# A change to a kernel

A Trainium2 kernel in raw Bass. Each change is traced through the code before it is run; then its result is given, and at the end why.

## The inputs

From the reference program:

~~~python
kernel_name = 'mk_vit_tower_postln_d1_tok_img768_r4_eac02f'
~~~

The reference program's inputs, by name, type and shape:

~~~text
x: float32 [16, 96, 96, 3]
L0_tok_W: float32 [768, 192]
L0_tok_b: float32 [192]
L0_attn_w_qkv: float32 [2304, 192]
L0_attn_w_out: float32 [192, 768]
L0_attn_b_out: float32 [192]
L0_attn_scale: float32 [12]
L0_ffn_Wr: float32 [192, 8]
L0_ffn_br: float32 [8]
L0_ffn_Wgu: float32 [8, 192, 384]
L0_ffn_bgu: float32 [8, 384]
L0_ffn_Wd: float32 [8, 192, 192]
L0_ffn_bd: float32 [8, 192]
~~~

## The kernel

This version passes the check below. Parts that the changes do not touch are left out, as marked.

~~~python
import math
import concourse.bass as bass
from concourse import mybir
from contextlib import ExitStack
D = 192
DA, DB = 128, 64
PD, NC = 768, 6
B, SEQ = 16, 36
T = B * SEQ
TH = T // 2
H, DH = 12, 64
NP = H // 2
E, FI = 8, 192
NPAIR = E // 2
NT = 3 * NPAIR
IMG = 3
GRP = IMG * SEQ
SIZES = [GRP] * (B // IMG) + [SEQ * (B % IMG)] * (B % IMG > 0)
OFFS = [GRP * g for g in range(len(SIZES))]
NG = len(SIZES)
NU = 2 * NG
BANK = 512
HB = 3
LN_EPS, NORM_EPS = 1e-5, 1e-8
ALPHA, LIMIT = 1.702, 7.0
MASKED = -2.0 ** 126
C_TOKB, C_BOUT, C_SCALE, C_BR, C_BGU, C_IOTA, C_WR, C_BD = 0, 2, 4, 10, 18, 42, 50, 66
C_SMALL = C_BD + D
TD = 96
NACT = 6
XW = T + D
def vit_layer(nc, xw, w_qkv_a, w_qkv_b, w_out, w_gu_a, w_gu_b, w_down, small, out):
    f32, f32r, bf16, u32 = mybir.dt.float32, mybir.dt.float32r, mybir.dt.bfloat16, mybir.dt.uint32
    ALU = mybir.AluOpType
    ACT = mybir.ActivationFunctionType
    X = mybir.AxisListType.X
    ctx = ExitStack()
    with ctx:
        def sb(name, shape, dt=f32):
            return ctx.enter_context(nc.sbuf_tensor(name, shape, dt))
        def sem(name):
            return ctx.enter_context(nc.semaphore(name))
        def f(ap):
            return ap.bitcast(f32)
# ... lines 45 to 58 left out
        V = sb("V", [128, NG, PD])
        Pr = sb("Pr", [128, 2, 6 * GRP])
        PT = sb("PT", [128, 2, 6 * GRP])
        oT = sb("oT", [128, 2, NP, GRP])
        h1 = sb("h1", [128, 2, 256])
        h1T = sb("h1T", [128, 2, T])
        w2T = sb("w2T", [40, T], f32r)
        glu = sb("glu", [128, 4, TH])
        upw = sb("upw", [128, 4, TH])
        acts = sb("acts", [128, NACT, TH])
        zT = sb("zT", [128, 2, TH])
        res = sb("res", [128, 6, D])
        ident = sb("ident", [128, 128])
        fold = sb("fold", [128, 128])
        minus_r = sb("minus_r", [128, 128], f32r)
        onehot_f = sb("onehot_f", [40, E * 128])
        onehot = sb("onehot", [40, E * 128], f32r)
        bd_hi = sb("bd_hi", [40, D], f32r)
        bd_lo = sb("bd_lo", [40, D], f32r)
        filler = sb("filler", [128, BANK], bf16)
        mask_lf = sb("mask_lf", [128, GRP])
        mask_rf = sb("mask_rf", [128, HB * GRP])
        mask_l = sb("mask_l", [128, GRP], bf16)
        mask_r = sb("mask_r", [128, HB * GRP], bf16)
        inv_scale = sb("inv_scale", [128, NP])
        bup1 = sb("bup1", [128, NT])
        half = sb("half", [128, 1])
# ... lines 86 to 90 left out
        mv = sb("mv", [128, 2])
        var_e = sb("var_e", [128, 1])
        rstd = sb("rstd", [128, 1])
# ... lines 94 to 99 left out
        ps = ctx.enter_context(nc.psum_tensor("ps", [128, 8, BANK], f32))
        def halves(bank):
            return ps[:, bank:bank + 2, 0:TH]
        def two(ap):
            return ap.rearrange("p (a n) -> p a n", a=2)
        s_x = [sem(f"s_x{i}") for i in range(NC)]
        s_wq = [sem(f"s_wq{i}") for i in range(6)]
        s_wg = [sem(f"s_wg{i}") for i in range(NPAIR)]
        s_wd = [sem(f"s_wd{i}") for i in range(2)]
        (s_small, s_wo, s_dup, s_out) = [sem(n) for n in ("s_small", "s_wo", "s_dup", "s_out")]
        (s_filler, s_fill, s_sel, s_const, s_smprep, s_bdhi, s_tok, s_hta, s_htd, s_hb,
         s_qk, s_sq, s_raw, s_ss, s_fold, s_rt1, s_eps, s_rec, s_r, s_v, s_vev, s_qn, s_kn0, s_kn,
         s_s, s_mx, s_sub, s_e, s_sum, s_rinv, s_p, s_pt, s_ptev, s_pv, s_oev, s_op,
         s_st, s_mv, s_ve, s_rstd, s_h1, s_ht, s_h1T, s_lgm, s_lg, s_top, s_gap, s_ti, s_idx, s_egap,
         s_rs, s_p1, s_sel0, s_sel1, s_w2, s_wt, s_whi, s_wlo,
         s_gm, s_um, s_bm, s_g, s_glu, s_u, s_b, s_act, s_dn, s_z, s_zt,
         s_zst, s_zmv, s_zve, s_zrstd, s_res) = [
            sem(n) for n in (
                "s_filler s_fill s_sel s_const s_smprep s_bdhi s_tok s_hta s_htd s_hb "
                "s_qk s_sq s_raw s_ss s_fold s_rt1 s_eps s_rec s_r s_v s_vev s_qn s_kn0 s_kn "
                "s_s s_mx s_sub s_e s_sum s_rinv s_p s_pt s_ptev s_pv s_oev s_op "
                "s_st s_mv s_ve s_rstd s_h1 s_ht s_h1T s_lgm s_lg s_top s_gap s_ti s_idx s_egap "
                "s_rs s_p1 s_sel0 s_sel1 s_w2 s_wt s_whi s_wlo "
                "s_gm s_um s_bm s_g s_glu s_u s_b s_act s_dn s_z s_zt "
                "s_zst s_zmv s_zve s_zrstd s_res").split()]
        uses = [("qk", m) for m in range(10)] + [("sum", 0), ("qk", 10), ("qk", 11), ("v", 0), ("v", 1), ("sum", 1)]
        uses += [("v", g) for g in range(2, NG)]
        slot = {use: 2 * (n % 4) for n, use in enumerate(uses)}
        def slot_read(use):
            n = uses.index(use)
            if n < 4:
                return None
            kind, j = uses[n - 4]
            return {"qk": s_raw, "sum": s_rt1, "v": s_vev}[kind], j + 1
        def s_bank(u):
            return 2 * (u % 2)
        O_BANK, W_COL = 6, HB * GRP
        L_BANK, HT_COL, LG_COL = 7, D, D + 2 * GRP
        ACC = 6
        def place(n):
            return n if n < Z0_AT else n + 1
        Z0_AT = NT + 4
        def e_bank(n):
            return 3 * (place(n) % 2)
        def z_bank(a):
            return 3 * ((Z0_AT if a == 0 else 2 * NT + 1) % 2)
        block = ctx.enter_context(nc.Block())
        @block.sync
        def _(sp):
            for c in range(NC):
                sp.dma_start(xs[:, c], xw[c]).then_inc(s_x[c], 16)
                if c == 0:
                    sp.dma_start(sm[:, :], small).then_inc(s_small, 16)
            for s in range(3):
                sp.dma_start(wqa[:, s], w_qkv_a[s]).then_inc(s_wq[2 * s], 16)
                sp.dma_start(wqb[0:64, s], w_qkv_b[s]).then_inc(s_wq[2 * s + 1], 16)
                sp.dma_start(wqb[64:128, s], w_qkv_b[s]).then_inc(s_wq[2 * s + 1], 16)
            sp.wait_ge(s_hta, 2)
            sp.dma_start(hT[64:128, 1, 0:TH], hT[0:64, 1, 0:TH]).then_inc(s_dup, 16)
            sp.wait_ge(s_htd, 2)
            sp.dma_start(hT[0:64, 1, TH:T], hT[64:128, 1, TH:T]).then_inc(s_dup, 16)
            sp.dma_start(wout[:, :, :], w_out).then_inc(s_wo, 16)
            for s in range(NPAIR):
                sp.dma_start(wga[:, s], w_gu_a[s]).then_inc(s_wg[s], 16)
                sp.dma_start(wgb[:, s], w_gu_b[s]).then_inc(s_wg[s], 16)
            for s in range(2):
                sp.dma_start(wd[:, 6 * s:6 * s + 6], w_down[s]).then_inc(s_wd[s], 16)
            for j in range(6):
                sp.wait_ge(s_res, j + 1)
                sp.dma_start(out[TD * j:TD * j + TD, :], res[0:TD, j, :]).then_inc(s_out, 16)
            sp.wait_ge(s_out, 16 * 6)
        @block.gpsimd
        def _(pool):
            nc.gpsimd.memset(filler[:, :], 0.0).then_inc(s_filler, 1)
            for t, value in ((ident[:, :], 0.0), (fold[:, :], 0.0), (onehot_f[:, :], 0.0), (mask_lf[:, :], 0.0),
                             (half[:, :], -0.5), (euler[:, :], math.e), (w2[:, :], 0.0), (mask_rf[:, :], MASKED)):
                nc.gpsimd.memset(t, value).then_inc(s_fill, 1)
            pool.wait_ge(s_fill, 8)
            def fill(ap, base, pattern, value, n):
                pool.wait_ge(s_sel, n)
                nc.gpsimd.affine_select(out=ap, in_=ap, compare_op=ALU.not_equal, fill=value, base=base,
                                        pattern=pattern, channel_multiplier=1).then_inc(s_sel, 1)
            nc.gpsimd.affine_select(out=ident[:, :], in_=ident[:, :], compare_op=ALU.not_equal, fill=1.0, base=0,
                                    pattern=[[-1, 128]], channel_multiplier=1).then_inc(s_sel, 1)
            fold3 = fold[:, :].rearrange("p (a n) -> p a n", a=2)
            fill(fold3, 0, [[0, 2], [-1, 64]], 1.0, 1)
            fill(fold3, -64, [[0, 2], [-1, 64]], 1.0, 2)
            fill(mask_lf[:, :].rearrange("p (a n) -> p a n", a=IMG), 0, [[-1, IMG], [0, SEQ]], 1.0, 3)
            fill(mask_rf[:, :].rearrange("p (h a n) -> p h a n", h=HB, a=IMG), 0, [[0, HB], [-1, IMG], [0, SEQ]], 0.0, 4)
            onehot3 = onehot_f[:, :].rearrange("p (e n) -> p e n", e=E)
            fill(onehot3, 0, [[-1, E], [0, 128]], 1.0, 5)
            fill(onehot3, -32, [[-1, E], [0, 128]], 1.0, 6)
            for m in (1, 2, 3, 4, 5, 7, 8, 9, 10, 11):
                t = m // NP
                pool.wait_ge(s_sq, m + 1)
                if m % NP > 1:
                    pool.wait_ge(s_ss, m - 1 - t)
                nc.gpsimd.tensor_tensor(ss[:, t], ss[:, t], sq[:, m % 3], ALU.add).then_inc(s_ss, 1)
            def k_norm(g):
                n, o = SIZES[g], OFFS[g]
                kk = qk[:, NP:2 * NP, o:o + n]
                if g == 1:
                    pool.wait_ge(s_r, 2)
                    pool.wait_ge(s_raw, 12)
                nc.gpsimd.tensor_tensor(kk, kk, rnorm[:, 1:2, o:o + n].to_broadcast([128, NP, n]),
                                        ALU.mult).then_inc(s_kn, 1)
            def probs(u):
                n = SIZES[u // 2]
                pool.wait_ge(s_rinv, u + 1)
                pp = Pr[0:n, u % 2, 0:6 * n].rearrange("p (h j) -> p h j", h=6)
                nc.gpsimd.tensor_tensor(pp, pp, rinv[0:n, u % 2, :].unsqueeze(2).to_broadcast([n, 6, n]),
                                        ALU.mult).then_inc(s_p, 1)
            def root(g, n, ve, done):
                pool.wait_ge(ve, g + 1)
                nc.gpsimd.tensor_tensor(rstd[0:n, :], var_e[0:n, :], half[0:n, :], ALU.pow).then_inc(done, 1)
            def gap_exp(g):
                n = SIZES[g]
                pool.wait_ge(s_gap, g + 1)
                nc.gpsimd.tensor_tensor(rt[0:n, 3:4], euler[0:n, :], rt[0:n, 2:3], ALU.pow).then_inc(s_egap, 1)
            k_norm(1)
            for k in range(0, 18):
                if k < NU:
                    probs(k)
                if k >= 3 and k % 2 == 1 and k // 2 - 1 < NG:
                    root(k // 2 - 1, SIZES[k // 2 - 1], s_ve, s_rstd)
                if k % 2 == 0 and 2 + k // 2 < NG:
                    k_norm(2 + k // 2)
                if k >= 4 and k % 2 == 0 and k // 2 - 2 < NG:
                    gap_exp(k // 2 - 2)
            for j in range(6):
                root(j, TD, s_zve, s_zrstd)
        @block.scalar
        def _(act):
            act.wait_ge(s_small, 16)
            nc.scalar.activation(bd_hi[:, :], sm[0:40, C_BD:C_SMALL], ACT.Copy).then_inc(s_bdhi, 1)
            act.wait_ge(s_tok, 1)
            nc.scalar.activation(hT[:, 0, 0:TH], ps[:, 4, 0:TH], ACT.Identity,
                                 bias=sm[:, C_TOKB:C_TOKB + 1]).then_inc(s_hta, 1)
            act.wait_ge(s_tok, 3)
            nc.scalar.activation(hT[0:64, 1, 0:TH], ps[0:64, 6, 0:TH], ACT.Identity,
                                 bias=sm[0:64, C_TOKB + 1:C_TOKB + 2]).then_inc(s_hta, 1)
            def square(m):
                act.wait_ge(s_qk, m + 1)
                if m % NP >= 4:
                    act.wait_ge(s_ss, m - 3 - m // NP)
                elif m >= NP and m % NP >= 1:
                    act.wait_ge(s_ss, 5)
                dst = ss[:, m // NP] if m % NP == 0 else sq[:, m % 3]
                nc.scalar.activation(two(dst), halves(slot["qk", m]), ACT.Square).then_inc(s_sq, 1)
            def root1(t):
                act.wait_ge(s_fold, t + 1)
                nc.scalar.activation(two(rnorm[:, t]), halves(slot["sum", t]), ACT.Sqrt).then_inc(s_rt1, 1)
            def root2(t):
                act.wait_ge(s_rec, t + 1)
                nc.scalar.activation(rnorm[:, t], rnorm[:, t], ACT.Sqrt).then_inc(s_r, 1)
            def h_bias(t):
                if t == 0:
                    act.wait_ge(s_hta, 2)
                    act.wait_ge(s_htd, 2)
                    act.wait_ge(s_dup, 32)
                nc.scalar.activation(hb[:, t], hT[:, t], ACT.Identity,
                                     bias=sm[:, C_BOUT + t:C_BOUT + t + 1]).then_inc(s_hb, 1)
            def v_evac(g):
                n = SIZES[g]
                act.wait_ge(s_v, g + 1)
                nc.scalar.activation(V[0:n, g].rearrange("p (a n) -> p a n", a=2),
                                     ps[0:n, slot["v", g]:slot["v", g] + 2, 0:PD // 2], ACT.Copy).then_inc(s_vev, 1)
            for m in range(10):
                square(m)
# ... lines 269 to 278 left out
            for g in range(2, NG):
                v_evac(g)
            def exps(u):
                n = SIZES[u // 2]
                act.wait_ge(s_sub, u + 1)
                if u >= 2:
                    act.wait_ge(s_pt, u - 1)
                b = s_bank(u)
                nc.scalar.activation(Pr[0:n, u % 2, 0:6 * n].rearrange("p (b n) -> p b n", b=2),
                                     ps[0:n, b:b + 2, 0:HB * n], ACT.Exp).then_inc(s_e, 1)
            def pt_evac(u):
                n = SIZES[u // 2]
                act.wait_ge(s_pt, u + 1)
                if u >= 2:
                    act.wait_ge(s_pv, u - 1)
                nc.scalar.activation(PT[0:n, u % 2, 0:6 * n].rearrange("p (b n) -> p b n", b=2),
                                     ps[0:n, 4:6, 0:HB * n], ACT.Copy).then_inc(s_ptev, 1)
            def o_evac(u):
                g, j = divmod(u, 2)
                n = SIZES[g]
                act.wait_ge(s_pv, u + 1)
                if g >= 2:
                    act.wait_ge(s_op, g - 1)
                nc.scalar.activation(oT[:, g % 2, 3 * j:3 * j + 3, 0:n],
                                     ps[:, O_BANK, 0:HB * n].rearrange("p (m n) -> p m n", m=3), ACT.Copy)\
                    .then_inc(s_oev, 1)
            def h1_evac(g):
                n, o = SIZES[g], OFFS[g]
                act.wait_ge(s_ht, g + 1)
                nc.scalar.activation(h1T[:, 0:2, o:o + n],
                                     ps[:, L_BANK, HT_COL:HT_COL + 2 * n].rearrange("p (k n) -> p k n", k=2),
                                     ACT.Copy).then_inc(s_h1T, 1)
            def w_hi(g):
                n, o = SIZES[g], OFFS[g]
                act.wait_ge(s_wt, g + 1)
                nc.scalar.activation(w2T[:, o:o + n], ps[0:40, O_BANK, W_COL:W_COL + n], ACT.Copy).then_inc(s_whi, 1)
            def expert(n):
                act.wait_ge(s_g, n + 1)
                nc.scalar.activation(glu[:, n % 4], glu[:, n % 4], ACT.Gelu_apprx_sigmoid).then_inc(s_glu, 1)
            for k in range(0, 20):
                if 2 <= k < NU + 2:
                    o_evac(k - 2)
                if k >= 4 and k % 2 == 0 and k // 2 - 2 < NG:
                    h1_evac(k // 2 - 2)
                if k < NU:
                    exps(k)
                if 1 <= k < NU + 1:
                    pt_evac(k - 1)
                if k >= 5 and k % 2 == 1 and k // 2 - 2 < NG:
                    w_hi(k // 2 - 2)
            for n in range(2 * NT):
                expert(n)
        @block.vector
        def _(dve):
            dve.wait_ge(s_small, 16)
            nc.vector.reciprocal(inv_scale[:, :], sm[:, C_SCALE:C_SCALE + NP]).then_inc(s_smprep, 1)
            nc.vector.tensor_scalar_add(bup1[:, :], sm[:, C_BGU:C_BGU + 2 * NT].rearrange(
                "p (s u k) -> p s u k", s=NPAIR, u=2)[:, :, 1], 1.0).then_inc(s_smprep, 1)
            dve.wait_ge(s_bdhi, 1)
            nc.vector.tensor_tensor(bd_lo[:, :], sm[0:40, C_BD:C_SMALL], f(bd_hi[:, :]),
                                    ALU.subtract).then_inc(s_smprep, 1)
            dve.wait_ge(s_sel, 7)
            nc.vector.tensor_scalar(minus_r[:, :], ident[:, :], -1.0, None, ALU.mult)
            nc.vector.tensor_copy(onehot[:, :], onehot_f[:, :])
            nc.vector.tensor_copy(mask_l[:, :], mask_lf[:, :])
# ... lines 344 to 351 left out
            def raw(m):
                dve.wait_ge(s_sq, m + 1)
                if m < NP:
                    nc.vector.tensor_scalar(two(qk[:, m]), halves(slot["qk", m]), inv_scale[:, m:m + 1], None,
                                            ALU.mult).then_inc(s_raw, 1)
                else:
                    nc.vector.tensor_copy(two(qk[:, m]), halves(slot["qk", m])).then_inc(s_raw, 1)
            def reciprocal(t):
                dve.wait_ge(s_rt1, t + 1)
                nc.vector.tensor_scalar_add(rnorm[:, t], rnorm[:, t], NORM_EPS).then_inc(s_eps, 1)
                dve.wait_ge(s_eps, t + 1)
                nc.vector.reciprocal(rnorm[:, t], rnorm[:, t]).then_inc(s_rec, 1)
            def q_norm(g):
                n, o = SIZES[g], OFFS[g]
                qq = qk[:, 0:NP, o:o + n]
                if g == 0:
                    dve.wait_ge(s_r, 1)
                    dve.wait_ge(s_raw, NP)
                nc.vector.tensor_tensor(qq, qq, rnorm[:, 0:1, o:o + n].to_broadcast([128, NP, n]),
                                        ALU.mult).then_inc(s_qn, 1)
            def first_k():
                kk = qk[:, NP:2 * NP, 0:GRP]
                dve.wait_ge(s_r, 2)
                dve.wait_ge(s_raw, 12)
                nc.vector.tensor_tensor(kk, kk, rnorm[:, 1:2, 0:GRP].to_broadcast([128, NP, GRP]),
                                        ALU.mult).then_inc(s_kn0, 1)
            dve.wait_ge(s_smprep, 3)
            for m in range(11):
# ... lines 380 to 385 left out
            first_k()
            def row_max(u):
                n = SIZES[u // 2]
                dve.wait_ge(s_s, u + 1)
                if u >= 2:
                    dve.wait_ge(s_sub, u - 1)
                b = s_bank(u)
                nc.vector.reduce_max(mx_r[0:n, u % 2, :].rearrange("p (b h) -> p b h", b=2),
                                     ps[0:n, b:b + 2, 0:HB * n].rearrange("p b (h j) -> p b h j", h=HB),
                                     X).then_inc(s_mx, 1)
            def sum_recip(u):
                n = SIZES[u // 2]
                dve.wait_ge(s_e, u + 1)
                nc.vector.reduce_sum(psum_e[0:n, u % 2, :], Pr[0:n, u % 2, 0:6 * n].rearrange("p (h j) -> p h j", h=6),
                                     X).then_inc(s_sum, 1)
                dve.wait_ge(s_sum, u + 1)
                if u >= 2:
                    dve.wait_ge(s_p, u - 1)
                nc.vector.reciprocal(rinv[0:n, u % 2, :], psum_e[0:n, u % 2, :]).then_inc(s_rinv, 1)
            def statistics(g, src, st_done, mv_done, ve_done):
                n = src.shape[0]
                nc.vector.bn_stats(stats[0:n, :], src).then_inc(st_done, 1)
                dve.wait_ge(st_done, g + 1)
                nc.vector.bn_aggr(mv[0:n, :], stats[0:n, :]).then_inc(mv_done, 1)
                dve.wait_ge(mv_done, g + 1)
                nc.vector.tensor_scalar_add(var_e[0:n, :], mv[0:n, 1:2], LN_EPS).then_inc(ve_done, 1)
            def ln1_stats(g):
                n = SIZES[g]
                dve.wait_ge(s_op, g + 1)
                if g >= 1:
                    dve.wait_ge(s_h1, g)
                statistics(g, ps[0:n, L_BANK, 0:D], s_st, s_mv, s_ve)
            def ln1(g):
                n = SIZES[g]
                dve.wait_ge(s_rstd, g + 1)
                if g >= 2:
                    dve.wait_ge(s_ht, g - 1)
                nc.vector.tensor_scalar(h1[0:n, g % 2, 0:D], ps[0:n, L_BANK, 0:D], mv[0:n, 0:1], rstd[0:n, 0:1],
                                        ALU.subtract, ALU.mult).then_inc(s_h1, 1)
            def router_top(g):
                n = SIZES[g]
                dve.wait_ge(s_lgm, g + 1)
                nc.vector.tensor_tensor(lg[0:n, :], ps[0:n, L_BANK, LG_COL:LG_COL + 8], sm[0:n, C_BR:C_BR + 8],
                                        ALU.add).then_inc(s_lg, 1)
                dve.wait_ge(s_lg, g + 1)
                nc.vector.max(top[0:n, :], lg[0:n, :]).then_inc(s_top, 1)
                dve.wait_ge(s_top, g + 1)
                nc.vector.tensor_tensor(rt[0:n, 2:3], top[0:n, 1:2], top[0:n, 0:1], ALU.subtract).then_inc(s_gap, 1)
                nc.vector.max_index(top_i[0:n, :], top[0:n, :], lg[0:n, :]).then_inc(s_ti, 1)
                dve.wait_ge(s_ti, g + 1)
                nc.vector.tensor_copy(rt[0:n, 0:2], top_i[0:n, 0:2]).then_inc(s_idx, 1)
            def router_weights(g):
                n = SIZES[g]
                iota = sm[0:n, C_IOTA:C_IOTA + 8]
                dve.wait_ge(s_egap, g + 1)
                nc.vector.tensor_scalar_add(rt[0:n, 6:7], rt[0:n, 3:4], 1.0).then_inc(s_rs, 1)
                dve.wait_ge(s_idx, g + 1)
                nc.vector.tensor_scalar(sel[0:n, 0], iota, rt[0:n, 1:2], rt[0:n, 3:4], ALU.is_equal,
                                        ALU.mult).then_inc(s_sel0, 1)
                dve.wait_ge(s_rs, g + 1)
                nc.vector.reciprocal(rt[0:n, 4:5], rt[0:n, 6:7]).then_inc(s_p1, 1)
                dve.wait_ge(s_sel0, g + 1)
                nc.vector.scalar_tensor_tensor(out=sel[0:n, 1], in0=iota, scalar=rt[0:n, 0:1], in1=sel[0:n, 0],
                                               op0=ALU.is_equal, op1=ALU.add).then_inc(s_sel1, 1)
                dve.wait_ge(s_sel1, g + 1)
                dve.wait_ge(s_p1, g + 1)
                if g >= 1:
                    dve.wait_ge(s_wt, g)
                nc.vector.tensor_scalar(w2[0:n, :].rearrange("p (a e) -> p a e", a=2)[:, :, 0:8],
                                        sel[0:n, 1:2, :].to_broadcast([n, 2, 8]), rt[0:n, 4:5], None,
                                        ALU.mult).then_inc(s_w2, 1)
            def w_lo(g):
                n, o = SIZES[g], OFFS[g]
                dve.wait_ge(s_whi, g + 1)
                nc.vector.tensor_tensor(w2T[32:40, o:o + n], ps[32:40, O_BANK, W_COL:W_COL + n],
                                        f(w2T[32:40, o:o + n]), ALU.subtract).then_inc(s_wlo, 1)
            def expert_in(n):
                c = n % NT
                s, k = divmod(c, 3)
                cg = C_BGU + 6 * s + k
                b = e_bank(n)
                dve.wait_ge(s_gm, n + 1)
                if n >= 4:
                    dve.wait_ge(s_act, n - 3)
                nc.vector.tensor_scalar(glu[:, n % 4], ps[:, b, 0:TH], sm[:, cg:cg + 1], LIMIT,
                                        ALU.add, ALU.min).then_inc(s_g, 1)
                dve.wait_ge(s_um, n + 1)
                nc.vector.tensor_scalar(upw[:, n % 4], ps[:, b + 1, 0:TH], bup1[:, c:c + 1], LIMIT + 1,
                                        ALU.add, ALU.min).then_inc(s_u, 1)
                if n >= 1:
                    expert_act(n - 1)
                dve.wait_ge(s_bm, n + 1)
                dve.wait_ge(s_u, n + 1)
                nc.vector.scalar_tensor_tensor(out=upw[:, n % 4], in0=upw[:, n % 4], scalar=1.0 - LIMIT,
                                               in1=ps[:, b + 2, 0:TH], op0=ALU.max, op1=ALU.mult).then_inc(s_b, 1)
            def expert_act(n):
                dve.wait_ge(s_glu, n + 1)
                dve.wait_ge(s_b, n + 1)
                if n >= NACT:
                    dve.wait_ge(s_dn, n - NACT + 1)
                nc.vector.tensor_tensor(acts[:, n % NACT], upw[:, n % 4], glu[:, n % 4], ALU.mult).then_inc(s_act, 1)
            def z_sum(a):
                cols = slice(TH * a, TH * a + TH)
                dve.wait_ge(s_dn, NT * (a + 1))
                if a == 1:
                    dve.wait_ge(s_zt, 1)
                nc.vector.tensor_tensor(zT[:, 0], ps[:, ACC, 0:TH], h1T[:, 0, cols], ALU.add).then_inc(s_z, 1)
                nc.vector.scalar_tensor_tensor(out=zT[:, 1], in0=h1T[:, 1, cols], scalar=0.5, in1=ps[:, ACC + 1, 0:TH],
                                               op0=ALU.mult, op1=ALU.add).then_inc(s_z, 1)
            def ln2(j):
                a, i = divmod(j, 3)
                tile = ps[0:TD, z_bank(a) + i // 2, D * (i % 2):D * (i % 2) + D]
                dve.wait_ge(s_zt, a + 1)
                if j >= 1:
                    dve.wait_ge(s_res, j)
                statistics(j, tile, s_zst, s_zmv, s_zve)
                dve.wait_ge(s_zrstd, j + 1)
                nc.vector.tensor_scalar(res[0:TD, j, :], tile, mv[0:TD, 0:1], rstd[0:TD, 0:1],
                                        ALU.subtract, ALU.mult).then_inc(s_res, 1)
            for k in range(0, 20):
                if k < NU:
                    row_max(k)
                if k >= 3 and k % 2 == 1 and k // 2 - 1 < NG:
                    ln1_stats(k // 2 - 1)
                if k >= 4 and k % 2 == 0 and k // 2 - 2 < NG:
                    router_top(k // 2 - 2)
                if k < NU:
                    sum_recip(k)
                if k >= 3 and k % 2 == 1 and k // 2 - 1 < NG:
                    ln1(k // 2 - 1)
                if k >= 5 and k % 2 == 1 and k // 2 - 2 < NG:
                    w_lo(k // 2 - 2)
                if k >= 4 and k % 2 == 0 and k // 2 - 2 < NG:
                    router_weights(k // 2 - 2)
                if k % 2 == 0 and 2 + k // 2 < NG:
                    q_norm(2 + k // 2)
            for n in range(2 * NT):
                expert_in(n)
                if n == NT + 2:
                    z_sum(0)
                if n == NT + 4:
                    for j in range(3):
                        ln2(j)
            expert_act(2 * NT - 1)
            z_sum(1)
            for j in range(3, 6):
                ln2(j)
        @block.tensor
        def _(pe):
            mm = nc.tensor.matmul
            def keep_warm(n):
                for _ in range(n):
                    mm(ps[:, 3, :], filler[:, 0:128], filler[:, :], start=True, stop=True)
            pe.wait_ge(s_filler, 1)
            keep_warm(14)
            for c in range(NC):
                pe.wait_ge(s_x[c], 16)
                first, last = c == 0, c == NC - 1
                for a in range(2):
# ... lines 545 to 552 left out
            def qk_unit(m):
# ... lines 554 to 560 left out
                for a in range(2):
                    if m == 0:
                        pe.wait_ge(s_htd if a else s_hta, 1)
                    mm(ps[:, b + a, 0:TH], wqa[:, s, cols], hT[:, 0, TH * a:TH * a + TH], start=True, stop=False)
                if p == 0:
                    pe.wait_ge(s_wq[2 * s + 1], 32)
                for a in range(2):
                    if m == 0:
                        pe.wait_ge(s_htd if a else s_hta, 2)
                    r = slice(64 * a, 64 * a + 64)
                    last = mm(ps[:, b + a, 0:TH], wqb[r, s, cols], hT[r, 1, TH * a:TH * a + TH], start=False, stop=True)
# ... lines 572 to 606 left out
            for g in range(2, NG):
                v_proj(g)
            def scores(u):
                g, j = divmod(u, 2)
                n, o = SIZES[g], OFFS[g]
                b = s_bank(u)
                if u == 0:
                    pe.wait_ge(s_const, 1)
                if u < 2:
                    pe.wait_ge(s_vev, u + 3)
                else:
                    pe.wait_ge(s_e, u - 1)
                for i in range(2):
                    mm(ps[0:n, b + i, 0:HB * n], mask_l[:, 0:n],
                       mask_r[:, :].rearrange("p (h j) -> p h j", h=HB)[:, :, 0:n], start=True, stop=False,
                       skip_group_check=True)
                pe.wait_ge(s_qn, g + 1)
                if g == 0:
                    pe.wait_ge(s_kn0, 1)
                else:
                    pe.wait_ge(s_kn, g)
                for m in range(3):
                    for i in range(2):
                        r = slice(64 * i, 64 * i + 64)
                        last = mm(ps[0:n, b + i, m * n:(m + 1) * n], qk[r, 3 * j + m, o:o + n],
                                  qk[r, NP + 3 * j + m, o:o + n], start=False, stop=False, skip_group_check=True)
                last.then_inc(s_s, 1)
            def subtract_max(u):
                n = SIZES[u // 2]
                b = s_bank(u)
                pe.wait_ge(s_mx, u + 1)
                for i in range(2):
                    last = mm(ps[0:n, b + i, 0:HB * n], minus_r[0:n, 0:n],
                              mx_r[0:n, u % 2, HB * i:HB * i + HB].unsqueeze(2).to_broadcast([n, HB, n]),
                              start=False, stop=True, skip_group_check=True)
                last.then_inc(s_sub, 1)
            def p_transpose(u):
                n = SIZES[u // 2]
                if u == 0:
                    pe.wait_ge(s_vev, NG - 1)
                else:
                    pe.wait_ge(s_ptev, u)
                pe.wait_ge(s_p, u + 1)
                for i in range(2):
                    for m in range(3):
                        last = nc.tensor.transpose(ps[0:n, 4 + i, m * n:(m + 1) * n],
                                                   Pr[0:n, u % 2, (3 * i + m) * n:(3 * i + m + 1) * n], ident[0:n, 0:n])
                last.then_inc(s_pt, 1)
            def weighted(u):
                g, j = divmod(u, 2)
                n = SIZES[g]
                pe.wait_ge(s_ptev, u + 1)
                if u == 0:
                    pe.wait_ge(s_vev, NG)
                else:
                    pe.wait_ge(s_oev, u)
                if u >= 4 and u % 2 == 0:
                    pe.wait_ge(s_wlo, u // 2 - 1)
                for m in range(3):
                    for i in range(2):
                        c = 128 * (3 * j + m) + 64 * i
                        last = mm(ps[64 * i:64 * i + 64, O_BANK, m * n:(m + 1) * n], V[0:n, g, c:c + 64],
                                  PT[0:n, u % 2, (3 * i + m) * n:(3 * i + m + 1) * n], start=True, stop=True)
                last.then_inc(s_pv, 1)
            def project(g):
                n, o = SIZES[g], OFFS[g]
                pe.wait_ge(s_oev, 2 * g + 2)
                if g == 0:
                    pe.wait_ge(s_wo, 16)
                    pe.wait_ge(s_hb, 2)
                else:
                    pe.wait_ge(s_h1, g)
                    pe.wait_ge(s_h1T, g)
                    pe.wait_ge(s_lg, g)
                tok = slice(o, o + n)
                for m in range(NP):
                    mm(ps[0:n, L_BANK, 0:D], oT[:, g % 2, m, 0:n], wout[:, m, :], start=(m == 0), stop=False,
                       skip_group_check=True)
                mm(ps[0:n, L_BANK, 0:DA], hb[:, 0, tok], ident[:, :], start=False, stop=False, skip_group_check=True)
                mm(ps[0:n, L_BANK, DA:D], hb[0:64, 1, tok], ident[0:64, 0:DB], start=False, stop=True,
                   skip_group_check=True).then_inc(s_op, 1)
            def h1_transpose(g):
                n = SIZES[g]
                pe.wait_ge(s_h1, g + 1)
                nc.tensor.transpose(ps[:, L_BANK, HT_COL:HT_COL + n], h1[0:n, g % 2, 0:DA], ident[0:n, 0:n])
                for i in range(2):
                    last = mm(ps[64 * i:64 * i + 64, L_BANK, HT_COL + n:HT_COL + 2 * n], h1[0:n, g % 2, DA:D],
                              ident[0:n, 0:n], start=True, stop=True, skip_group_check=True)
                last.then_inc(s_ht, 1)
            def logits(g):
                n, o = SIZES[g], OFFS[g]
                tok = slice(o, o + n)
                pe.wait_ge(s_h1T, g + 1)
                out_ap = ps[0:n, L_BANK, LG_COL:LG_COL + 8]
                mm(out_ap, h1T[:, 0, tok], sm[:, C_WR:C_WR + 8], start=True, stop=False, skip_group_check=True)
                mm(out_ap, h1T[0:64, 1, tok], sm[0:64, C_WR + 8:C_WR + 16], start=False, stop=True,
                   skip_group_check=True).then_inc(s_lgm, 1)
            def w_transpose(g):
                n = SIZES[g]
                pe.wait_ge(s_w2, g + 1)
                pe.wait_ge(s_oev, min(2 * g + 4, NU))
                nc.tensor.transpose(ps[0:40, O_BANK, W_COL:W_COL + n], w2[0:n, 0:40], ident[0:n, 0:n]).then_inc(s_wt, 1)
            def expert(n):
                a, c = divmod(n, NT)
                s, k = divmod(c, 3)
                cols = slice(TH * a, TH * a + TH)
                b = e_bank(n)
                if n == 0:
                    pe.wait_ge(s_e, NU)
                    pe.wait_ge(s_h1T, 3)
                    pe.wait_ge(s_wlo, 3)
                if n == 1:
                    pe.wait_ge(s_ptev, NU)
                if n == NT:
                    pe.wait_ge(s_h1T, NG)
                if a == 0 and k == 0:
                    pe.wait_ge(s_wg[s], 32)
                back = [q for q in range(2 * NT) if place(q) == place(n) - 2]
                z_back = place(n) - 2 == Z0_AT
                if z_back:
                    pe.wait_ge(s_res, 3)
                for u in range(2):
                    if back:
                        pe.wait_ge((s_g, s_u)[u], back[0] + 1)
                    mm(ps[:, b + u, 0:TH], wga[:, s, 384 * u + 128 * k:384 * u + 128 * k + 128], h1T[:, 0, cols],
                       start=True, stop=False)
                for u in range(2):
                    r = slice(64 * u, 64 * u + 64)
                    last = mm(ps[:, b + u, 0:TH], wgb[r, s, 128 * k:128 * k + 128], h1T[r, 1, cols],
                              start=False, stop=True)
                    last.then_inc((s_gm, s_um)[u], 1)
                if back:
                    pe.wait_ge(s_b, back[0] + 1)
                if n == NT:
                    pe.wait_ge(s_wlo, NG)
                first = 256 * s + (0, 128, 64)[k]
                mm(ps[:, b + 2, 0:TH], onehot[:, first:first + 128], w2T[:, cols], start=True, stop=True)\
                    .then_inc(s_bm, 1)
            def down_bias(a):
                if a == 0:
                    pe.wait_ge(s_oev, NU)
                    pe.wait_ge(s_wlo, NG)
                    pe.wait_ge(s_lg, NG)
                else:
                    pe.wait_ge(s_z, 2)
                cols = slice(TH * a, TH * a + TH)
                for part, begin in ((bd_hi, True), (bd_lo, False)):
                    mm(ps[:, ACC, 0:TH], part[:, 0:DA], w2T[:, cols], start=begin, stop=False, skip_group_check=True)
                    mm(ps[0:64, ACC + 1, 0:TH], part[:, DA:D], w2T[:, cols], start=begin, stop=False,
                       skip_group_check=True)
            def down(n):
                a, c = divmod(n, NT)
                if a == 0 and c % 6 == 0:
                    pe.wait_ge(s_wd[c // 6], 16)
                pe.wait_ge(s_act, n + 2)
                for i in range(2):
                    mm(ps[:, ACC, 0:TH], wd[:, c + i, 0:DA], acts[:, (n + i) % NACT], start=False,
                       stop=(c + i == NT - 1), skip_group_check=True)
                for i in range(2):
                    last = mm(ps[64 * i:64 * i + 64, ACC + 1, 0:TH], wd[:, c + i, DA:D], acts[:, (n + i) % NACT],
                              start=(i == 1 and c == 0), stop=(c == NT - 2), skip_group_check=True)
                    last.then_inc(s_dn, 1)
            def z_tiles(a):
                b = z_bank(a)
                pe.wait_ge(s_z, 2 * a + 2)
                if a == 0:
                    pe.wait_ge(s_g, Z0_AT - 1)
                    pe.wait_ge(s_u, Z0_AT - 1)
                else:
                    pe.wait_ge(s_g, 2 * NT)
                    pe.wait_ge(s_u, 2 * NT)
                for i in range(3):
                    o = D * (i % 2)
                    tok = slice(TD * i, TD * i + TD)
                    nc.tensor.transpose(ps[0:TD, b + i // 2, o:o + DA], zT[:, 0, tok], ident[:, :])
                    last = mm(ps[0:TD, b + i // 2, o + DA:o + D], zT[:, 1, tok], fold[:, 0:DB], start=True, stop=True)
                last.then_inc(s_zt, 1)
            for k in range(0, 20):
                if k < NU:
                    scores(k)
                if 2 <= k < NU + 2:
                    weighted(k - 2)
                if k >= 4 and k % 2 == 0 and k // 2 - 2 < NG:
                    h1_transpose(k // 2 - 2)
                if k < NU:
                    subtract_max(k)
                if 1 <= k < NU + 1:
                    p_transpose(k - 1)
                if k >= 4 and k % 2 == 0 and k // 2 - 2 < NG:
                    logits(k // 2 - 2)
                if k >= 5 and k % 2 == 1 and k // 2 - 2 < NG:
                    w_transpose(k // 2 - 2)
                if k >= 3 and k % 2 == 1 and k // 2 - 1 < NG:
                    project(k // 2 - 1)
            down_bias(0)
            for n in range(2 * NT):
                expert(n)
                if n == NT + 3:
                    down_bias(1)
                    z_tiles(0)
                if n >= 3 and n % 2 == 1:
                    down(n - 3)
            down(2 * NT - 2)
            z_tiles(1)
def kernel(x, L0_tok_W, L0_tok_b, L0_attn_w_qkv, L0_attn_w_out, L0_attn_b_out, L0_attn_scale, L0_ffn_Wr, L0_ffn_br,
           L0_ffn_Wgu, L0_ffn_bgu, L0_ffn_Wd, L0_ffn_bd):
    import numpy as np
    import concourse.bacc as bacc
    from concourse.bass_utils import run_bass_kernel_spmd
    def arr(a):
        return np.asarray(a)
    p = 16
    xT = arr(x).reshape(B, 6, p, 6, p, 3).transpose(2, 4, 5, 0, 1, 3).reshape(NC, 128, T)
    w_tok = arr(L0_tok_W).reshape(NC, 128, D)
# ... lines 821 to 823 left out
    def tiles(a):
        lead = a.shape[0]
        a = a.reshape(lead, NPAIR, 2, 2, FI)
        full = a[..., :DA].transpose(0, 1, 3, 2, 4).reshape(lead, NPAIR, 2, 2 * DA)
        rest = a[..., DA:].transpose(0, 1, 3, 2, 4).reshape(lead, NPAIR, 2, 2 * DB)
        return np.concatenate([full, rest], axis=3).reshape(lead, NPAIR, 6 * 128)
# ... lines 830 to 850 left out
    for name, a in ins.items():
        arrays[name] = np.ascontiguousarray(a)
        aps.append(nc.dram_tensor(name, a.shape, mybir.dt.float32, kind="ExternalInput").ap())
    out = nc.dram_tensor("out", (T, D), mybir.dt.float32, kind="ExternalOutput").ap()
# ... lines 855 to 858 left out
~~~

## The check

Each version is built for the chip and then run in the instruction-level simulator with its race detector on. The run must end, and the outputs must be finite and agree with the reference within bounds. A version can fail by a data race, a semaphore race, a deadlock, NaN or inf, wrong values, a read of memory that it has not written, or a refusal by the build. The simulator fills memory that was never written with NaN and refuses most reads of bytes that still belong to an earlier tile.

## Change 1, to the kernel above

~~~diff
--- before.py
+++ after.py
@@ -27,7 +27,7 @@
 C_TOKB, C_BOUT, C_SCALE, C_BR, C_BGU, C_IOTA, C_WR, C_BD = 0, 2, 4, 10, 18, 42, 50, 66
 C_SMALL = C_BD + D
 TD = 96
-NACT = 6
+NACT = 8
 XW = T + D
 def vit_layer(nc, xw, w_qkv_a, w_qkv_b, w_out, w_gu_a, w_gu_b, w_down, small, out):
     f32, f32r, bf16, u32 = mybir.dt.float32, mybir.dt.float32r, mybir.dt.bfloat16, mybir.dt.uint32
@@ -68,6 +68,11 @@
         acts = sb("acts", [128, NACT, TH])
         zT = sb("zT", [128, 2, TH])
         res = sb("res", [128, 6, D])
+        zs = sb("zs", [128, 3, D])
+        zstats = sb("zstats", [128, 3, 6])
+        zmv = sb("zmv", [128, 2, 3, 2])
+        zvar = sb("zvar", [128, 2, 3])
+        zrstd = sb("zrstd", [128, 2, 3])
         ident = sb("ident", [128, 128])
         fold = sb("fold", [128, 128])
         minus_r = sb("minus_r", [128, 128], f32r)
@@ -112,7 +117,7 @@
          s_s, s_mx, s_sub, s_e, s_sum, s_rinv, s_p, s_pt, s_ptev, s_pv, s_oev, s_op,
          s_st, s_mv, s_ve, s_rstd, s_h1, s_ht, s_h1T, s_lgm, s_lg, s_top, s_gap, s_ti, s_idx, s_egap,
          s_rs, s_p1, s_sel0, s_sel1, s_w2, s_wt, s_whi, s_wlo,
-         s_gm, s_um, s_bm, s_g, s_glu, s_u, s_b, s_act, s_dn, s_z, s_zt,
+         s_gm, s_um, s_bm, s_g, s_glu, s_u, s_b, s_act, s_dn, s_z, s_zt, s_zs,
          s_zst, s_zmv, s_zve, s_zrstd, s_res) = [
             sem(n) for n in (
                 "s_filler s_fill s_sel s_const s_smprep s_bdhi s_tok s_hta s_htd s_hb "
@@ -120,7 +125,7 @@
                 "s_s s_mx s_sub s_e s_sum s_rinv s_p s_pt s_ptev s_pv s_oev s_op "
                 "s_st s_mv s_ve s_rstd s_h1 s_ht s_h1T s_lgm s_lg s_top s_gap s_ti s_idx s_egap "
                 "s_rs s_p1 s_sel0 s_sel1 s_w2 s_wt s_whi s_wlo "
-                "s_gm s_um s_bm s_g s_glu s_u s_b s_act s_dn s_z s_zt "
+                "s_gm s_um s_bm s_g s_glu s_u s_b s_act s_dn s_z s_zt s_zs "
                 "s_zst s_zmv s_zve s_zrstd s_res").split()]
         uses = [("qk", m) for m in range(10)] + [("sum", 0), ("qk", 10), ("qk", 11), ("v", 0), ("v", 1), ("sum", 1)]
         uses += [("v", g) for g in range(2, NG)]
@@ -218,16 +223,18 @@
                 nc.gpsimd.tensor_tensor(rt[0:n, 3:4], euler[0:n, :], rt[0:n, 2:3], ALU.pow).then_inc(s_egap, 1)
             k_norm(1)
             for k in range(0, 18):
+                if k >= 4 and k % 2 == 0 and k // 2 - 2 < NG:
+                    root(k // 2 - 2, SIZES[k // 2 - 2], s_ve, s_rstd)
+                if k >= 5 and k % 2 == 1 and k // 2 - 2 < NG:
+                    gap_exp(k // 2 - 2)
                 if k < NU:
                     probs(k)
-                if k >= 3 and k % 2 == 1 and k // 2 - 1 < NG:
-                    root(k // 2 - 1, SIZES[k // 2 - 1], s_ve, s_rstd)
                 if k % 2 == 0 and 2 + k // 2 < NG:
                     k_norm(2 + k // 2)
-                if k >= 4 and k % 2 == 0 and k // 2 - 2 < NG:
-                    gap_exp(k // 2 - 2)
-            for j in range(6):
-                root(j, TD, s_zve, s_zrstd)
+            for a in range(2):
+                pool.wait_ge(s_zve, a + 1)
+                nc.gpsimd.tensor_tensor(zrstd[0:TD, a, :], zvar[0:TD, a, :], half[0:TD, :].to_broadcast([TD, 3]),
+                                        ALU.pow).then_inc(s_zrstd, 1)
         @block.scalar
         def _(act):
             act.wait_ge(s_small, 16)
@@ -315,19 +322,40 @@
             def expert(n):
                 act.wait_ge(s_g, n + 1)
                 nc.scalar.activation(glu[:, n % 4], glu[:, n % 4], ACT.Gelu_apprx_sigmoid).then_inc(s_glu, 1)
-            for k in range(0, 20):
+            def z_evac():
+                act.wait_ge(s_zt, 1)
+                nc.scalar.activation(zs[0:TD, 0:2, :], ps[0:TD, z_bank(0), 0:2 * D].rearrange("p (i n) -> p i n", i=2),
+                                     ACT.Copy).then_inc(s_zs, 1)
+                nc.scalar.activation(zs[0:TD, 2, :], ps[0:TD, z_bank(0) + 1, 0:D], ACT.Copy).then_inc(s_zs, 1)
+            for k in range(0, NU):
+                if k < NU:
+                    exps(k)
                 if 2 <= k < NU + 2:
                     o_evac(k - 2)
+                if 1 <= k < NU + 1:
+                    pt_evac(k - 1)
                 if k >= 4 and k % 2 == 0 and k // 2 - 2 < NG:
                     h1_evac(k // 2 - 2)
-                if k < NU:
-                    exps(k)
-                if 1 <= k < NU + 1:
-                    pt_evac(k - 1)
-                if k >= 5 and k % 2 == 1 and k // 2 - 2 < NG:
-                    w_hi(k // 2 - 2)
-            for n in range(2 * NT):
+                if k >= 6 and k % 2 == 0 and k // 2 - 3 < NG:
+                    w_hi(k // 2 - 3)
+            o_evac(10)
+            h1_evac(4)
+            w_hi(3)
+            pt_evac(11)
+            expert(0)
+            o_evac(11)
+            expert(1)
+            expert(2)
+            w_hi(4)
+            expert(3)
+            h1_evac(5)
+            expert(4)
+            expert(5)
+            w_hi(5)
+            for n in range(6, 2 * NT):
                 expert(n)
+                if n == NT + 3:
+                    z_evac()
         @block.vector
         def _(dve):
             dve.wait_ge(s_small, 16)
@@ -492,44 +520,75 @@
                 nc.vector.tensor_tensor(zT[:, 0], ps[:, ACC, 0:TH], h1T[:, 0, cols], ALU.add).then_inc(s_z, 1)
                 nc.vector.scalar_tensor_tensor(out=zT[:, 1], in0=h1T[:, 1, cols], scalar=0.5, in1=ps[:, ACC + 1, 0:TH],
                                                op0=ALU.mult, op1=ALU.add).then_inc(s_z, 1)
-            def ln2(j):
-                a, i = divmod(j, 3)
-                tile = ps[0:TD, z_bank(a) + i // 2, D * (i % 2):D * (i % 2) + D]
-                dve.wait_ge(s_zt, a + 1)
-                if j >= 1:
-                    dve.wait_ge(s_res, j)
-                statistics(j, tile, s_zst, s_zmv, s_zve)
-                dve.wait_ge(s_zrstd, j + 1)
-                nc.vector.tensor_scalar(res[0:TD, j, :], tile, mv[0:TD, 0:1], rstd[0:TD, 0:1],
-                                        ALU.subtract, ALU.mult).then_inc(s_res, 1)
-            for k in range(0, 20):
-                if k < NU:
-                    row_max(k)
-                if k >= 3 and k % 2 == 1 and k // 2 - 1 < NG:
-                    ln1_stats(k // 2 - 1)
+            def z_tile(a, i):
+                if a == 0:
+                    return zs[0:TD, i, :]
+                return ps[0:TD, z_bank(1) + i // 2, D * (i % 2):D * (i % 2) + D]
+            def ln2_stats(a):
+                if a == 0:
+                    dve.wait_ge(s_zs, 2)
+                else:
+                    dve.wait_ge(s_zt, 2)
+                for i in range(3):
+                    nc.vector.bn_stats(zstats[0:TD, i, :], z_tile(a, i)).then_inc(s_zst, 1)
+                for i in range(3):
+                    dve.wait_ge(s_zst, 3 * a + i + 1)
+                    nc.vector.bn_aggr(zmv[0:TD, a, i, :], zstats[0:TD, i, :]).then_inc(s_zmv, 1)
+                dve.wait_ge(s_zmv, 3 * a + 3)
+                nc.vector.tensor_scalar_add(zvar[0:TD, a, :], zmv[0:TD, a, :, 1], LN_EPS).then_inc(s_zve, 1)
+            def ln2_scale(a):
+                dve.wait_ge(s_zrstd, a + 1)
+                for i in range(3):
+                    nc.vector.tensor_scalar(res[0:TD, 3 * a + i, :], z_tile(a, i), zmv[0:TD, a, i, 0:1],
+                                            zrstd[0:TD, a, i:i + 1], ALU.subtract, ALU.mult).then_inc(s_res, 1)
+            row_max(0)
+            for k in range(0, NU):
                 if k >= 4 and k % 2 == 0 and k // 2 - 2 < NG:
+                    ln1_stats(k // 2 - 2)
+                if k >= 7 and k % 2 == 1 and k // 2 - 3 < NG:
+                    w_lo(k // 2 - 3)
+                if k >= 5 and k % 2 == 1 and k // 2 - 2 < NG:
                     router_top(k // 2 - 2)
+                if k + 1 < NU:
+                    row_max(k + 1)
+                if k >= 4 and k % 2 == 0 and k // 2 - 2 < NG:
+                    ln1(k // 2 - 2)
                 if k < NU:
                     sum_recip(k)
-                if k >= 3 and k % 2 == 1 and k // 2 - 1 < NG:
-                    ln1(k // 2 - 1)
                 if k >= 5 and k % 2 == 1 and k // 2 - 2 < NG:
-                    w_lo(k // 2 - 2)
-                if k >= 4 and k % 2 == 0 and k // 2 - 2 < NG:
                     router_weights(k // 2 - 2)
                 if k % 2 == 0 and 2 + k // 2 < NG:
                     q_norm(2 + k // 2)
-            for n in range(2 * NT):
+            ln1_stats(4)
+            expert_in(0)
+            ln1(4)
+            w_lo(3)
+            router_top(4)
+            expert_in(1)
+            router_weights(4)
+            expert_in(2)
+            ln1_stats(5)
+            expert_in(3)
+            ln1(5)
+            w_lo(4)
+            expert_in(4)
+            router_top(5)
+            expert_in(5)
+            router_weights(5)
+            expert_in(6)
+            w_lo(5)
+            for n in range(7, 2 * NT):
                 expert_in(n)
                 if n == NT + 2:
                     z_sum(0)
-                if n == NT + 4:
-                    for j in range(3):
-                        ln2(j)
+                if n == NT + 5:
+                    ln2_stats(0)
+                if n == NT + 6:
+                    ln2_scale(0)
             expert_act(2 * NT - 1)
             z_sum(1)
-            for j in range(3, 6):
-                ln2(j)
+            ln2_stats(1)
+            ln2_scale(1)
         @block.tensor
         def _(pe):
             mm = nc.tensor.matmul
@@ -660,8 +719,8 @@
                     pe.wait_ge(s_vev, NG)
                 else:
                     pe.wait_ge(s_oev, u)
-                if u >= 4 and u % 2 == 0:
-                    pe.wait_ge(s_wlo, u // 2 - 1)
+                if u >= 5 and u % 2 == 1:
+                    pe.wait_ge(s_wlo, (u - 3) // 2)
                 for m in range(3):
                     for i in range(2):
                         c = 128 * (3 * j + m) + 64 * i
@@ -704,7 +763,7 @@
             def w_transpose(g):
                 n = SIZES[g]
                 pe.wait_ge(s_w2, g + 1)
-                pe.wait_ge(s_oev, min(2 * g + 4, NU))
+                pe.wait_ge(s_oev, min(2 * g + 5, NU))
                 nc.tensor.transpose(ps[0:40, O_BANK, W_COL:W_COL + n], w2[0:n, 0:40], ident[0:n, 0:n]).then_inc(s_wt, 1)
             def expert(n):
                 a, c = divmod(n, NT)
@@ -724,7 +783,7 @@
                 back = [q for q in range(2 * NT) if place(q) == place(n) - 2]
                 z_back = place(n) - 2 == Z0_AT
                 if z_back:
-                    pe.wait_ge(s_res, 3)
+                    pe.wait_ge(s_zs, 2)
                 for u in range(2):
                     if back:
                         pe.wait_ge((s_g, s_u)[u], back[0] + 1)
@@ -781,31 +840,56 @@
                     nc.tensor.transpose(ps[0:TD, b + i // 2, o:o + DA], zT[:, 0, tok], ident[:, :])
                     last = mm(ps[0:TD, b + i // 2, o + DA:o + D], zT[:, 1, tok], fold[:, 0:DB], start=True, stop=True)
                 last.then_inc(s_zt, 1)
-            for k in range(0, 20):
+            scores(0)
+            for k in range(0, NU):
                 if k < NU:
-                    scores(k)
+                    subtract_max(k)
+                if k + 1 < NU:
+                    scores(k + 1)
                 if 2 <= k < NU + 2:
                     weighted(k - 2)
-                if k >= 4 and k % 2 == 0 and k // 2 - 2 < NG:
-                    h1_transpose(k // 2 - 2)
-                if k < NU:
-                    subtract_max(k)
                 if 1 <= k < NU + 1:
                     p_transpose(k - 1)
                 if k >= 4 and k % 2 == 0 and k // 2 - 2 < NG:
-                    logits(k // 2 - 2)
-                if k >= 5 and k % 2 == 1 and k // 2 - 2 < NG:
-                    w_transpose(k // 2 - 2)
+                    h1_transpose(k // 2 - 2)
+                if k >= 6 and k % 2 == 0 and k // 2 - 3 < NG:
+                    w_transpose(k // 2 - 3)
                 if k >= 3 and k % 2 == 1 and k // 2 - 1 < NG:
                     project(k // 2 - 1)
+                if k >= 4 and k % 2 == 0 and k // 2 - 2 < NG:
+                    logits(k // 2 - 2)
+            expert(0)
+            weighted(10)
+            h1_transpose(4)
+            p_transpose(11)
+            w_transpose(3)
+            logits(4)
+            weighted(11)
+            expert(1)
+            expert(2)
+            project(5)
+            w_transpose(4)
+            expert(3)
+            expert(4)
+            h1_transpose(5)
+            expert(5)
+            logits(5)
+            expert(6)
+            w_transpose(5)
+            expert(7)
             down_bias(0)
-            for n in range(2 * NT):
+            down(0)
+            for n in range(8, 2 * NT):
                 expert(n)
                 if n == NT + 3:
                     down_bias(1)
                     z_tiles(0)
-                if n >= 3 and n % 2 == 1:
-                    down(n - 3)
+                if n == 8:
+                    down(2)
+                if n >= 9 and n % 2 == 1:
+                    down(n - 5 if n < 12 else n - 3)
+                if n == 12:
+                    down(8)
             down(2 * NT - 2)
             z_tiles(1)
 def kernel(x, L0_tok_W, L0_tok_b, L0_attn_w_qkv, L0_attn_w_out, L0_attn_b_out, L0_attn_scale, L0_ffn_Wr, L0_ffn_br,
~~~

### Trace

1. Hunks in order.
 - `NACT` 6 to 8: buffer `acts`, the `% NACT` indices, the `s_dn` wait in `expert_act`.
 - New SBUF `zs`, `zstats`, `zmv`, `zvar`, `zrstd`; new semaphore `s_zs`, added in both lists at the same place.
 - Pool: `root` and `gap_exp` move ahead of `probs`; final roots become two `[96,3]` powers on `s_zve`/`s_zrstd`.
 - ACT: new `z_evac` reads banks 0 and 1; loop shortened to 12 trips, with a hand-written tail.
 - DVE: `ln2` split into `ln2_stats`/`ln2_scale`; loop shifted, with a tail.
 - PE: `weighted` waits on `s_wlo` for odd u; `w_transpose` waits `min(2*g+5, NU)`; `expert` z_back waits `s_zs` 2; loop, tail and `down` schedule reordered.

2. Constants: `SIZES` = five 108 and one 36, NG=6, NU=12, NT=12, Z0_AT=16, TH=288. `z_bank(0)`=0, `z_bank(1)`=3. Even places use banks 0-2, odd places 3-5. Both semaphore lists gain `s_zs` after `s_zt`, so names stay aligned.

3. Space. Growth is 2304 (`acts`) + 2304 (`zs`) + 72 + 48 + 24 + 24 = 4776 bytes per partition. Printed buffers come to about 85.6 KB with the growth. Lines 45 to 58 and 86 to 90 are left out. Sizes inferred from use (`qk` 27648, `xs` 18432, `wqa`+`wqb` 18432, `wga` 12288, and so on) add about 123 KB, giving near 209 KB against about 212,800 bytes. The exact total cannot be formed; no overflow is shown.

4. Scores pipeline. PE starts `scores(0)`, then trip k does `subtract_max(k)`, `scores(k+1)`. At k=0 `scores(1)` waits `s_vev` 4, already given by ACT's `v_evac` loop. At k=5 `scores(6)` writes banks 0-1 after `s_e` 5, exp(4). At k=10 `scores(11)` waits `s_e` 10. DVE gives `row_max(k+1)` in trip k, before `sum_recip(k)`, so `subtract_max(k+1)` finds `s_mx`. `mx_r` reuse is held by `s_sub >= u-1`. `q_norm(3)` runs in DVE trip 2 and `k_norm(3)` in Pool trip 2, ahead of `scores(6)`. No cycle here.

5. Does a middle trip close on itself? Trip 6: PE runs sub(6), scores(7), weighted(4), p_transpose(5), h1_transpose(1), w_transpose(0), logits(1). ACT runs exps(6), o_evac(4), pt_evac(5), h1_evac(1), w_hi(0). DVE runs ln1_stats(1) (`s_op` 2 from PE trip 5), row_max(7), ln1(1), sum_recip(6), q_norm(5). Pool runs root(1), probs(6), k_norm(5). `w_transpose(0)` needs `s_w2` 1, from router_weights(0) in DVE trip 5, and `s_oev` 5, from o_evac(4). Trip 7: `weighted(5)` waits `s_wlo` 1; `w_lo(0)` stands at the head of DVE trip 7 and needs w_hi(0) of ACT trip 6. `project(2)` needs `s_lg` 2, router_top(1), in DVE trip 7 behind that w_lo. Each wait points backward.

6. Bank 6. Could ACT's `o_evac` collide with DVE's `w_lo`? The Trainium skill's PSUM page makes even read against read on one bank and quadrant an error. `w_transpose(g)` follows `weighted(2g+4)` and waits `s_oev` 2g+5, so that evacuation is over. The next `weighted(2g+5)` waits `s_wlo >= g+1`. For g=3 the tail has `s_oev` 11, then `weighted(11)` with `s_wlo` 4. For g=4 and 5, `s_oev` 12 holds. Does `w_transpose(5)` overtake `w_lo(4)`? PE passes `expert(6)` first, which waits `s_b` 5, and `expert_in(4)` is behind `w_lo(4)`; it also waits `s_w2` 6. DVE is strict FIFO, and nothing is open.

7. Bank 7. The order project, h1_transpose, logits, next project is kept: project(4) closes trip 11, then h1_transpose(4), logits(4), project(5), h1_transpose(5), logits(5). `project(5)` waits `s_h1` 5, `s_h1T` 5, `s_lg` 5. `down_bias(0)` waits `s_lg` 6. The single-slot `mv`, `var_e` and `rstd` are still guarded by `s_h1 >= g`, and `ln1(g-1)` waited `s_rstd`.

8. Early experts. `expert(0)` writes banks 0-2 after `s_e` 12, so exps(11) has left bank 2. It reads columns 0:288 of `h1T` and `w2T`; three groups cover 324, given by `s_h1T` 3 and `s_wlo` 3 (w_lo(2), DVE trip 11). Later evacuations write from column 324, so no overlap. `expert(1)` takes banks 3-5 after `s_ptev` 12.

9. Tail by queue.
 - DVE: expert_in(0) needs only PE's expert(0); ln1(4) then frees h1_transpose(4).
 - ACT: o_evac(10), h1_evac(4), w_hi(3), pt_evac(11) match weighted(10), h1_transpose(4), w_transpose(3), p_transpose(11). weighted(11) needs w_lo(3), just after ln1(4).
 - expert_in(1) needs expert(1) and `s_glu` 1, before o_evac(11). router_weights(4) needs Pool trip 13, gap_exp(4), and `s_wt` 4.
 - ln1_stats(5) needs project(5), which precedes expert(3). ln1(5) needs root(5), Pool trip 14. w_lo(4) needs w_hi(4), placed before ACT's expert(3).
 - router_top(5) needs logits(5), behind PE's expert(5), which needs `s_b` 4 only. router_weights(5) precedes expert_in(6); w_transpose(5) follows expert(6); w_hi(5) follows ACT's expert(5). `down_bias(0)` finds `s_wlo` 6 after w_lo(5).
 No cycle.

10. Is every `down` issued once? down(0); n=8 gives 2; n=9 gives 4; 11 gives 6; 12 gives 8; 13 gives 10; 15 gives 12; up to 23 giving 20; then 22. With `NACT` 8, `expert_act(8)` overwrites slot 0 after `s_dn` 1, its previous reader. `down(8)` after expert(12) waits `s_act` 10; act(9) needs `s_dn` 2, given by down(0). `expert(13)` needs b(11), act(10), `s_dn` 3, from down(2). The ring closes.

11. First half end. z_sum(0) follows expert_in(14) and waits `s_dn` 12, from down(10) after expert(13). PE's expert(15), down_bias(1) (`s_z` 2), then z_tiles(0) (`s_g`, `s_u` 15) write banks 0-1. ACT's `z_evac` follows expert(15), which needs expert_in(15), free by then. Both reads match the layout: tiles 0 and 1 in bank 0 columns 0:384, tile 2 in bank 1 columns 0:192.

12. `expert(17)` drops the `s_res` wait for `s_zs` 2, and its `back` list is empty. Who orders its write of bank 2 after expert_in(14)'s read? `expert(16)` has back q=15 and waits `s_b` 16 just before, which includes 15. Banks 0 and 1 are released by both `s_zs` increments. The old `s_res` wait protected nothing else on PE.

13. New LN2. `ln2_stats(0)` after expert_in(17) waits `s_zs` 2; aggregates wait `s_zst` 1, 2, 3 and then 4, 5, 6; `zvar` waits `s_zmv` 3 and 6. The DVE hazard of a stale `[P,1]` statistic is covered, as `zmv` was waited and `zrstd` arrives by `s_zrstd` a+1. `zstats` is rewritten only after `s_zmv` 3. All Pool operands (`zvar`, `half`, `zrstd`) are SBUF, shape `[96,3]`. `res` fills slots 0-5 with six `s_res` increments, matching the output DMAs. z_tiles(1) in banks 3-4 waits `s_g` and `s_u` 24; ln2_scale(1) reads them under `s_zt` 2.

14. Weighing. No missing order, cycle, unwritten read or bad index was found. The riskiest new access is expert(17)'s overwrite of banks 0-2, closed by `pe.wait_ge(s_zs, 2)` together with expert(16)'s `pe.wait_ge(s_b, back[0] + 1)` at 16. Residual doubt lies in the unseen allocations and the hand-written tail. The forecast is a pass.

Verdict before the run: it passes the check (chance of passing: 86 in 100).

### Result

The version passed the check. It also gave the right result on a Trainium2 chip.

## Why change 1 passed

A near version deadlocked:

~~~text
DeadlockException: Deadlock detected!
simulate(): machine quiescent with 36 timeline(s) still parked — deadlock:
  core 0 I-1732: parked on SemWait { wait: SyncWait { sync_type: semaphore, id: 154, ant_name: Some("s_ptev"), wait_mode: sem_ge_imm, wait_value: Some(12), wait_reg: None }, receive_overhead_ns: 29 }
  core 0 I-211: parked on SemWait { wait: SyncWait { sync_type: semaphore, id: 168, ant_name: Some("s_gap"), wait_mode: sem_ge_imm, wait_value: Some(5), wait_reg: None }, receive_overhead_ns: 35 }
[cut]
~~~

From that version to this one (the hunks that bear on the fault; 4 others are left out):

~~~diff
--- before.py
+++ after.py
@@ -816,5 +842,5 @@
                 last.then_inc(s_zt, 1)
             scores(0)
-            for k in range(0, 17):
+            for k in range(0, NU):
                 if k < NU:
                     subtract_max(k)
@@ -823,6 +849,4 @@
                 if 2 <= k < NU + 2:
                     weighted(k - 2)
-                for n in {12: (0, 1), 13: (2,), 14: (4,), 15: (6,)}.get(k, ()):
-                    expert(n)
                 if 1 <= k < NU + 1:
                     p_transpose(k - 1)
@@ -831,10 +855,27 @@
                 if k >= 6 and k % 2 == 0 and k // 2 - 3 < NG:
                     w_transpose(k // 2 - 3)
-                for n in {13: (3,), 14: (5,), 15: (7,)}.get(k, ()):
-                    expert(n)
                 if k >= 3 and k % 2 == 1 and k // 2 - 1 < NG:
                     project(k // 2 - 1)
                 if k >= 4 and k % 2 == 0 and k // 2 - 2 < NG:
                     logits(k // 2 - 2)
+            expert(0)
+            weighted(10)
+            h1_transpose(4)
+            p_transpose(11)
+            w_transpose(3)
+            logits(4)
+            weighted(11)
+            expert(1)
+            expert(2)
+            project(5)
+            w_transpose(4)
+            expert(3)
+            expert(4)
+            h1_transpose(5)
+            expert(5)
+            logits(5)
+            expert(6)
+            w_transpose(5)
+            expert(7)
             down_bias(0)
             down(0)
~~~

It holds because `p_transpose(11)` is issued before `expert(1)` on the tensor queue. `expert(1)` carries `if n == 1: pe.wait_ge(s_ptev, NU)`, so it needs 12 evacuations. The twelfth is `pt_evac(11)`, which waits `s_pt` 12, and only `p_transpose(11)` supplies that. This version's tail has `expert(0)`, `weighted(10)`, `h1_transpose(4)`, `p_transpose(11)`, and later `expert(1)`. On the scalar queue `pt_evac(11)` comes after `w_hi(3)`, whose producer `w_transpose(3)` needs neither `s_ptev` 12 nor `expert(1)`.

The near version issued `{12: (0, 1), ...}` ahead of `p_transpose(k - 1)` in trip 12. `expert(1)` then waited for a transpose behind it in its own queue. The message shows `s_ptev` at wait value 12, which fits that line; that I-1732 is `expert(1)` is likely, since the message gives no engine.

I-211 waits `s_gap` 5. That is likely `gap_exp(4)`, a consequence: `router_top(4)` needs `logits(4)`, also behind the blocked `expert(1)`.

The deciding rule comes from the code: a wait must not stand ahead of its only supplier in one queue. That the queue cannot step over it rests on the Trainium skill's PSUM page: matmuls start and complete in program order.

The trace in hindsight. The forecast was right. Step 9 decided it by pairing `pt_evac(11)` with `p_transpose(11)`, and step 8 had named `s_ptev` 12. Neither set that wait against the position of `p_transpose(11)` in the tensor queue, the one ordering the near version got wrong; step 14 put the top risk at `expert(17)` instead.

Step 9 is false in "which needs `s_b` 4 only": `expert(5)` has `back` q=3 and waits `s_g` 4, `s_u` 4 and `s_b` 4. All three come from `expert_in(3)`, so no cycle follows.

Step 3 rested on left-out allocations and inferred sizes; the result settles that the build fits. It also settles the doubt about the hand-written tail. The chip run gave the right result too.

To carry over. When a software-pipelined loop is unrolled by hand and later-phase work is moved forward, check for each moved call that whatever its one-off waits need from the same queue, such as `p_transpose(11)` for `s_ptev` 12 here, is issued earlier on that queue, and that suppliers on other engines do not depend on the moved call.
